# A change to a kernel

A Trainium2 kernel in raw Bass. Each change is traced through the code before it is run; then its result is given, and at the end why.

## The inputs

From the reference program:

~~~python
kernel_name = 'mk_adj_preln_d2_adj_r2_6a01e2'
_drawn_inputs = setup_inputs
def setup_inputs(seed: int=0):
    np.random.seed(seed)
    _w = jnp.asarray
    def _rec_inputs():
        import jax
        import jax.numpy as jnp
        _gk = jax.random.key(seed)
        x = -0.0005207 + 1.001 * jax.random.normal(jax.random.fold_in(_gk, 1), (8192, 128), jnp.float32)
        _a = jax.random.bernoulli(jax.random.fold_in(_gk, 2), 0.000488281, (8192, 8192))
        _a = jnp.logical_or(_a, jnp.swapaxes(_a, -1, -2))
        _a = jnp.logical_or(_a, jnp.eye(8192, dtype=bool))
        adj = _a.astype(jnp.int32)
        return (x, adj)
    x, adj = _rec_inputs()
    def _L0_gnn_setup():
        import jax, jax.numpy as jnp
        import numpy as np
        ALPHA = 0.2
        NEG_INF = -9000000000000000.0
        key = jax.random.key(seed)
        k1, k2, k3, k4 = jax.random.split(key, 4)
        N, F_in, F_out = (4096, 128, 128)
        x = jax.random.normal(k1, (N, F_in), dtype=jnp.float32)
        adj = jax.random.randint(k2, (N, N), 0, 2, dtype=jnp.int32)
        W = jax.random.normal(k3, (F_in, F_out), dtype=jnp.float32) * (1.0 / np.sqrt(F_in))
        a = jax.random.normal(k4, (2 * F_out, 1), dtype=jnp.float32) * 0.05
        return {'x': x, 'adj': adj, 'W': W, 'a': a}
    _L0_gnn_all = _L0_gnn_setup()
    _L0_gnn_in = {k: v for k, v in _L0_gnn_all.items() if k in ('W', 'a')}
    del _L0_gnn_all
    def _L1_gnn_setup():
        import math
        import jax, jax.numpy as jnp
        import numpy as np
        N = 4096
        F_IN = 128
        F_OUT = 128
        key = jax.random.key(seed)
        ks = jax.random.split(key, 9)
        s = 1.0 / math.sqrt(F_IN)
        return {'x': jax.random.normal(ks[0], (N, F_IN), dtype=jnp.float32), 'adj': jax.random.randint(ks[1], (N, N), 0, 2, dtype=jnp.int32), 'Wq': jax.random.uniform(ks[2], (F_OUT, F_IN), jnp.float32, -s, s), 'bq': jax.random.uniform(ks[3], (F_OUT,), jnp.float32, -s, s), 'Wk': jax.random.uniform(ks[4], (F_OUT, F_IN), jnp.float32, -s, s), 'bk': jax.random.uniform(ks[5], (F_OUT,), jnp.float32, -s, s), 'Wv': jax.random.uniform(ks[6], (F_OUT, F_IN), jnp.float32, -s, s), 'bv': jax.random.uniform(ks[7], (F_OUT,), jnp.float32, -s, s)}
    _L1_gnn_all = _L1_gnn_setup()
    _L1_gnn_in = {k: v for k, v in _L1_gnn_all.items() if k in ('Wq', 'bq', 'Wk', 'bk', 'Wv', 'bv')}
    del _L1_gnn_all
    return {'x': x, 'adj': adj, 'L0_gnn_W': _L0_gnn_in['W'], 'L0_gnn_a': _L0_gnn_in['a'], 'L1_gnn_Wq': _L1_gnn_in['Wq'], 'L1_gnn_bq': _L1_gnn_in['bq'], 'L1_gnn_Wk': _L1_gnn_in['Wk'], 'L1_gnn_bk': _L1_gnn_in['bk'], 'L1_gnn_Wv': _L1_gnn_in['Wv'], 'L1_gnn_bv': _L1_gnn_in['bv']}
def setup_inputs(seed=0):
    import zlib
    import numpy as np
    out = dict(_drawn_inputs(seed))
    spreads = {}
    factors = {'L1_gnn_Wq': 4.857, 'L1_gnn_bq': 8.0, 'L1_gnn_Wk': 4.468, 'L1_gnn_bk': 8.0}
    for name, (base, spread) in spreads.items():
        noise = np.random.default_rng([zlib.crc32(name.encode()), seed]).standard_normal(out[name].shape)
        drawn = base * np.exp(spread * noise) if base else spread * noise
        out[name] = jnp.asarray(drawn.astype(out[name].dtype))
    for name, factor in factors.items():
        out[name] = (out[name] * factor).astype(out[name].dtype)
    return out
~~~

## The kernel

This version passes the check below. Parts that the changes do not touch are left out, as marked.

~~~python
from contextlib import ExitStack
import concourse.bass as bass
from concourse import mybir
P = 128
F32 = mybir.dt.float32
F16 = mybir.dt.float16
BF16 = mybir.dt.bfloat16
I32 = mybir.dt.int32
U32 = mybir.dt.uint32
U16 = mybir.dt.uint16
ALU = mybir.AluOpType
ACT = mybir.ActivationFunctionType
AX = mybir.AxisListType
# ... lines 14 to 17 left out
PLACE = 64
# ... lines 19 to 22 left out
SLOTS = 24
REGULAR = 6
OVER = SLOTS - REGULAR
OWN = 1 + REGULAR
CHUNKS = 3
# ... lines 28 to 33 stand in the diff
WIDTH = 132
LISTED = 129
DEALT = 155
def two_layer_graph_attention(nc, x, adj, W, a, Wq, bq, Wk, bk, Wv, bv, out):
    N, D = x.shape
    assert D == P and N == SEGS * 512
    T = N // P
    G = T // GROUP
    SCALE = float(D) ** -0.5
    DE = D + 1
# ... lines 44 to 48 left out
    table1 = nc.dram_tensor("table1", [N + 1, D], F32, kind="Internal").ap()
    with ExitStack() as ctx:
        ARENA = 53000
        arena = ctx.enter_context(nc.sbuf_tensor("arena", [P, ARENA], F32))
        psum = ctx.enter_context(nc.psum_tensor("psum", [P, 8, 512], F32))
        sem = lambda name: ctx.enter_context(nc.semaphore(name))
        top = [0]
        def place(shape, dt=F32):
# ... lines 57 to 72 left out
        X = place([T, D])
        ident = place([P])
        ones = place([DE])
        bvrow = place([D])
        mix = place([2, DE])
        mix_bias = place([2, DE])
        mix_col = place([2])
        proj = place([2, D])
        obias = place([2, D])
        eps = place([1])
# ... lines 83 to 91 left out
        end_all = place([T])
        pre_all = place([T])
        idx_all = place([T, ROWS - 1], U32)
        slot_all = place([T, CHUNKS])
        pad_all = place([T, 1 + SLOTS], BF16)
        iota_q = place([CHUNKS])
        iota_over = place([OVER])
        iota16 = place([QCOLS], F16)
        mine = place([GROUP, QCOLS])
        from_end = place([QCOLS], F16)
        hot = place([GROUP, CHUNKS, OVER])
        pad = place([GROUP, 1 + SLOTS])
        idx_now = place([GROUP, ROWS - 1], U32)
        owned_list = place([GROUP, CHUNKS, DEALT])
        owned = owned_list[:, :, :, 0:P]
        early = top[0]
        Gt = place([GROUP, ROWS, WIDTH])
        weighted = place([CHUNKS, P])
        acc_sb = place([2, WIDTH])
        l10 = place([2, ROWS])
        slot_e = place([2, CHUNKS, OVER])
        S = place([2, 1 + SLOTS])
# ... lines 114 to 116 left out
        rinv = place([2, 1])
        pos = place([2, D])
        zexp = place([2, D])
        y = place([2, D])
        layers = top[0]
        top[0] = early
# ... lines 123 to 138 left out
        wh_rows = place([4, 2, WIDTH])
        assert top[0] <= early + (GROUP * ROWS - 1) * WIDTH
# ... lines 141 to 148 stand in the diff
        place16 = place([512], BF16)
# ... lines 150 to 174 left out
        m_root = place([GROUP])
# ... lines 176 to 187 stand in the diff
        mean_w = place([T])
# ... lines 189 to 211 left out
        bank = lambda n: psum[:, n, :]
        V = [bank(0), bank(1)]
        deal_ps = [bank(2 + k)[:, 0:CHUNKS * DEALT].rearrange("p (c k) -> p c k", c=CHUNKS) for k in range(2)]
        acc_ps = [bank(4), bank(5)]
        by_slot_ps = [bank(6)[:, 32 * k:32 * k + OVER] for k in range(2)]
        max_ps = [bank(6)[:, 64 + 8 * k:64 + 8 * k + CHUNKS] for k in range(2)]
        ends_ps = bank(7)[:, 0:2]
# ... lines 219 to 228 stand in the diff
        pool_consts = sem("pool_consts")
# ... lines 230 to 261 left out
        fe_done = sem("fe_done")
        mine_done = sem("mine_done")
        deal_done = sem("deal_done")
        pick_done = sem("pick_done")
        idx_done = sem("idx_done")
        idx_kept = sem("idx_kept")
        owned_done = sem("owned_done")
# ... lines 269 to 271 left out
        rows_in = [[sem(f"rows_in{k}{n}") for n in range(BATCHES)] for k in range(GROUP)]
        self_in = [sem(f"self_in{k}") for k in range(GROUP)]
        e_done = sem("e_done")
        score_done = sem("score_done")
        slot_e_done = sem("slot_e_done")
        scattered = sem("scattered")
        s_done = sem("s_done")
        max_done = sem("max_done")
# ... lines 280 to 282 left out
        weighted_done = sem("weighted_done")
        acc_done = sem("acc_done")
        chained = sem("chained")
        summed = sem("summed")
        rinv_done = sem("rinv_done")
        post_done = sem("post_done")
        y_done = sem("y_done")
        x_done = sem("x_done")
# ... lines 291 to 293 left out
        shift_done = sem("shift_done")
# ... lines 295 to 310 stand in the diff
        w_gap_done = sem("w_gap_done")
# ... lines 312 to 347 left out
        WCH = 512
        WCHUNKS = N // WCH
        PER_QUARTER = max(QUARTER // WCH, 1)
        WTILES = WCH // P
# ... lines 352 to 355 left out
        PAIRS = T // 2
        UNITS = T // 2
        def live(t, lag):
            return not isinstance(t, int) or 0 <= t - lag < T
        def at_least(eng, what, n):
            if not isinstance(n, int) or n > 0:
                eng.wait_ge(what, n)
        def unrolled(body, end):
            for g in range(end):
                body(g)
        def bodies(eng, body, lo, hi, end):
            for g in range(lo):
                body(g)
            with eng.Fori(lo, hi) as g:
                body(g)
            for g in range(hi, end):
                body(g)
# ... lines 373 to 381 left out
        one = lambda v: v.rearrange("p (o k) -> p o k", o=1)
        @block.sync
        def _(sp):
# ... lines 385 to 420 left out
            with sp.If(whole > 0):
# ... lines 422 to 425 left out
                for layer in range(2):
                    def load_whole(t, first):
                        for q in range(QUARTERS):
                            if layer or not first:
                                sp.wait_ge(w_adj_used[q], t + layer * T)
                            elif q == 0:
                                sp.wait_ge(w_x_again, 16)
                            sp.dma_start(wadj[:, q, :], adj[bass.ds(t * P, P), q * QUARTER:(q + 1) * QUARTER])\
                              .then_inc(w_adj_in[q], 16)
                    counted(sp, T, load_whole)
                sp.wait_ge(w_x_done, 2 * T)
                sp.dma_start(out_tiles, X[:, :, :]).then_inc(out_written, 16)
                sp.wait_ge(out_written, 16)
# ... lines 439 to 457 stand in the diff
            small = dict(channel_multiplier=0, allow_small_or_imprecise_dtypes=True)
            scratch_u, scratch_p, scratch_q = hT[:, 0, 0:P], h_rows.rearrange("p a b d -> p (a b d)"), mine[:, 0, :]
            nc.gpsimd.memset(ones[:, :], 1.0).then_inc(pool_consts, 1)
            pool.wait_ge(pool_consts, 1)
            nc.gpsimd.affine_select(out=ident[:, :], in_=ones[:, 0:P], compare_op=ALU.is_equal, fill=0.0, base=0,
                                    pattern=[[-1, P]], channel_multiplier=1).then_inc(pool_consts, 1)
            nc.gpsimd.affine_select(out=scratch_u, in_=ones[:, 0:P], compare_op=ALU.is_ge, fill=0.0, base=0,
                                    pattern=[[1, P]], channel_multiplier=-1).then_inc(pool_consts, 1)
            nc.gpsimd.memset(eps[:, :], EPS).then_inc(pool_consts, 1)
# ... lines 467 to 504 left out
            with pool.If(whole > 0):
                for layer in range(2):
                    with pool.Fori(0, WCHUNKS) as i:
                        pool.wait_ge(w_h_done, (i + 1) * WTILES + layer * T)
                        nc.gpsimd.tensor_copy(wH[:, bass.ds(i * WTILES, WTILES), :], wstage[:, :, :]).then_inc(w_h_kept, 1)
                    pool.wait_ge(w_ht_done, (layer + 1) * WCHUNKS)
                    def copy_rows(i, first):
                        if layer or not first:
                            pool.wait_ge(w_u_done, i + layer * T)
# ... lines 514 to 531 stand in the diff
            dve.wait_ge(consts_in, 16 * 9)
            dve.wait_ge(pool_consts, 15)
            nc.vector.tensor_scalar(spread[:, 0, :], ones[:, 0:D], bq_c, None, ALU.mult).then_inc(spread_done, 1)
            nc.vector.tensor_scalar(spread[:, 1, :], ones[:, 0:D], a2_c, None, ALU.mult).then_inc(spread_done, 1)
            nc.vector.tensor_copy(wk_bk[:, 0:D], wk_sb).then_inc(spread_done, 1)
            nc.vector.tensor_copy(wk_bk[:, D:DE], bk_c).then_inc(spread_done, 1)
            nc.vector.tensor_copy(ident16[:, :], ident[:, :]).then_inc(dve_consts, 1)
# ... lines 539 to 729 left out
            def spread_scores(tt, k, r):
                dve.wait_ge(score_done, tt + 1)
                nc.vector.tensor_tensor(slot_e[:, k, :, :], hot[:, r, :, :], cut_k(l10[:, k, OWN:ROWS], OVER), ALU.mult)\
                  .then_inc(slot_e_done, 1)
# ... lines 734 to 742 left out
            def maxima(tt, k, r):
                nc.vector.tensor_tensor(S[:, k, 0:OWN], l10[:, k, 0:OWN], pad[:, r, 0:OWN], ALU.add).then_inc(s_done, 1)
                dve.wait_ge(scattered, tt + 1)
                nc.vector.tensor_tensor(S[:, k, OWN:], by_slot_ps[k], pad[:, r, OWN:], ALU.add).then_inc(s_done, 1)
                dve.wait_ge(s_done, 2 * tt + 2)
                nc.vector.tensor_reduce(neg_max[:, k, :], S[:, k, :], AX.X, ALU.max, negate=True).then_inc(max_done, 1)
            def below(tt, k):
                dve.wait_ge(max_spread, tt + 1)
                nc.vector.tensor_tensor(gap[:, k, :], l10[:, k, OWN:ROWS], max_ps[k], ALU.add).then_inc(gap_done, 1)
            def weigh(tt, k, r):
                dve.wait_ge(p_done, 2 * tt + 2)
                dve.wait_ge(owned_done, tt + 1)
                nc.vector.tensor_tensor(weighted[:, :, :], owned[:, r, :, :], cut_k(p10[:, k, OWN:ROWS], P), ALU.mult)\
                  .then_inc(weighted_done, 1)
            def add_slot(tt, k, r, c, width):
                if c:
                    dve.wait_ge(chained, OWN * tt + c)
                    nc.vector.scalar_tensor_tensor(out=acc_sb[:, k, 0:width], in0=Gt[:, r, c, 0:width], scalar=p10[:, k, c:c + 1],
                                                   in1=acc_sb[:, k, 0:width], op0=ALU.mult, op1=ALU.add).then_inc(chained, 1)
                else:
                    nc.vector.tensor_scalar(acc_sb[:, k, 0:width], Gt[:, r, 0, 0:width], p10[:, k, 0:1], None, ALU.mult)\
                      .then_inc(chained, 1)
            def total(tt, k, width):
                dve.wait_ge(acc_done, tt + 1)
                dve.wait_ge(chained, OWN * (tt + 1))
                nc.vector.tensor_tensor(acc_sb[:, k, 0:width], acc_ps[k][:, 0:width], acc_sb[:, k, 0:width], ALU.add)\
                  .then_inc(summed, 1)
                dve.wait_ge(summed, tt + 1)
                nc.vector.reciprocal(rinv[:, k, :], acc_sb[:, k, width - 1:width]).then_inc(rinv_done, 1)
            def finish(w, tt, k):
                at = bass.ds(w, 1)
                at_least(dve, x_done, tt - 1)
                dve.wait_ge(post_done, tt + 1)
                nc.vector.scalar_tensor_tensor(out=y[:, k, :], in0=zexp[:, k, :], scalar=1.0, in1=pos[:, k, :],
                                               op0=ALU.min, op1=ALU.add).then_inc(y_done, 1)
                dve.wait_ge(y_done, tt + 1)
                nc.vector.scalar_tensor_tensor(out=X[:, at, :], in0=y[:, k:k + 1, :], scalar=-1.0, in1=X[:, at, :],
                                               op0=ALU.add, op1=ALU.add).then_inc(x_done, 1)
# ... lines 781 to 885 left out
            with dve.If(whole > 0):
# ... lines 887 to 907 left out
                for layer in range(2):
# ... lines 909 to 917 left out
                    with dve.Fori(0, T) as i:
# ... lines 919 to 950 left out
                        nc.vector.scalar_tensor_tensor(out=wz[:, :], in0=bank(5)[:, 0:D], scalar=wrrec[:, 0:1],
                                                       in1=obias[:, layer, :], op0=ALU.mult, op1=ALU.add).then_inc(w_z_done, 1)
                        dve.wait_ge(w_z_done, t + 1)
                        nc.vector.tensor_scalar(wzneg[:, :], wz[:, :], 0.0, None, ALU.min).then_inc(w_zneg_done, 1)
                        nc.vector.tensor_scalar(wzpos[:, :], wz[:, :], 0.0, -1.0, ALU.max, ALU.add).then_inc(w_zpos_done, 1)
                        dve.wait_ge(w_zexp_done, t + 1)
                        dve.wait_ge(w_zpos_done, t + 1)
                        nc.vector.tensor_tensor(wzpos[:, :], wzpos[:, :], wzexp[:, :], ALU.add).then_inc(w_y_done, 1)
                        dve.wait_ge(w_y_done, t + 1)
# ... lines 960 to 1023 stand in the diff
            act.dma_start(diag[:, :], flat[0:N * N:N + 1].rearrange("(t p) -> p t", p=P),
# ... lines 1025 to 1027 left out
            def read_quarter(tile, k, q, nth):
                act.wait_ge(adj_in[k][q], 16 * nth)
                nc.scalar.activation(mask[:, k, q * QUARTER:(q + 1) * QUARTER], adj_sb[:, k, q, :], ACT.Relu,
                                     accum_out=sum_all[:, bass.ds(tile, 1), q:q + 1].rearrange("p o c -> p (o c)"))\
                  .then_inc(mask_done, 1)
            def start_rows(i):
                at_least(act, h_turned, i - 1)
                for n in range(2):
                    m = 2 * i + n
                    nc.scalar.activation(h_rows[:, i % 2, n, :], X[:, m, :], ACT.Relu, bias=shift[:, m:m + 1],
                                         scale=rstd[:, m:m + 1]).then_inc(h_done, 1)
# ... lines 1039 to 1051 left out
            def prob_rows(tt, k):
                act.wait_ge(max_done, tt + 1)
                nc.scalar.activation(p10[:, k, 0:OWN], S[:, k, 0:OWN], ACT.Exp, bias=neg_max[:, k, :]).then_inc(p_done, 1)
            def prob_over(tt, k):
                act.wait_ge(gap_done, tt + 1)
                nc.scalar.activation(p10[:, k, OWN:ROWS], gap[:, k, :], ACT.Exp).then_inc(p_done, 1)
# ... lines 1058 to 1099 left out
            with act.If(whole > 0):
# ... lines 1101 to 1103 left out
                for layer in range(2):
# ... lines 1105 to 1117 left out
                    with act.Fori(0, T) as i:
# ... lines 1119 to 1123 left out
                        for c in range(WCHUNKS):
                            act.wait_ge(w_s_done, WCHUNKS * t + c + 1)
                            nc.scalar.activation(wS[:, c * WCH:(c + 1) * WCH], wpsS[c % 2], ACT.Identity,
                                                 bias=wcbias[:, 0:1], scale=1.0 if layer == 0 else SCALE).then_inc(w_s_moved, 1)
                        act.wait_ge(w_nmax_done, t + 1)
                        nc.scalar.activation(wS[:, :], wS[:, :], ACT.Exp, bias=wnmax[:, 0:1], accum_out=wrsum[:, 0:1])\
                          .then_inc(w_exp_done, 1)
                        for c in range(WCHUNKS):
# ... lines 1132 to 1134 left out
                            nc.scalar.activation(wPT[:, c % 2, :], wpsT[c % 2], ACT.Identity).then_inc(w_pt_done, 1)
# ... lines 1136 to 1168 stand in the diff
            pe.wait_ge(pool_consts, 15)
            nc.tensor.transpose(bank(2)[:, 0:D], w_sb, ident[:, :]).then_inc(w_turned, 1)
            nc.tensor.transpose(bank(2)[:, D:2 * D], wv_sb, ident[:, :]).then_inc(w_turned, 1)
# ... lines 1172 to 1209 left out
            def scatter(tt, k, r):
                pe.wait_ge(slot_e_done, tt + 1)
                pe.wait_ge(owned_done, tt + 1)
                for c in range(CHUNKS):
                    last = nc.tensor.matmul(by_slot_ps[k], owned[:, r, c, :], slot_e[:, k, c, :], start=(c == 0),
                                            stop=(c == CHUNKS - 1))
                last.then_inc(scattered, 1)
            def spread_max(tt, k, r):
                pe.wait_ge(max_done, tt + 1)
                for c in range(CHUNKS):
                    last = nc.tensor.matmul(max_ps[k][:, c:c + 1], mine[:, r, c * P:(c + 1) * P], neg_max[:, k, :],
                                            start=True, stop=True)
                last.then_inc(max_spread, 1)
            def sum_up(tt, k, r, width):
                pe.wait_ge(weighted_done, tt + 1)
                for c in range(CHUNKS):
                    last = nc.tensor.matmul(acc_ps[k][:, 0:width], weighted[:, c, :], Gt[:, r, OWN + c, 0:width],
                                            start=(c == 0), stop=(c == CHUNKS - 1))
                last.then_inc(acc_done, 1)
# ... lines 1229 to 1270 left out
            with pe.If(whole > 0):
                for layer in range(2):
# ... lines 1273 to 1283 left out
                    with pe.Fori(0, T) as i:
# ... lines 1285 to 1296 left out
                        def weigh(c):
                            pe.wait_ge(w_pt_done, WCHUNKS * t + c + 1)
                            for n in range(WTILES):
                                last = nc.tensor.matmul(bank(4)[:, 0:P], wH[:, c * WTILES + n, :],
                                                        wPT[:, c % 2, n * P:(n + 1) * P], start=(c == 0 and n == 0),
                                                        stop=(c == WCHUNKS - 1 and n == WTILES - 1))
                            last.then_inc(w_pt_used, 1)
                        for c in range(WCHUNKS):
                            if c >= 2:
                                pe.wait_ge(w_pt_done, WCHUNKS * t + c - 1)
                            for n in range(WTILES):
                                at = c * WCH + n * P
                                last = nc.tensor.transpose(wpsT[c % 2][:, n * P:(n + 1) * P], wS[:, at:at + P], ident[:, :])
                            last.then_inc(w_p_turned, 1)
                            if c >= 1:
                                weigh(c - 1)
                        weigh(WCHUNKS - 1)
                        pe.wait_ge(w_pt_used, WCHUNKS * t + WCHUNKS)
                        pe.sem_inc(w_a_done, 1)
                        pe.wait_ge(w_at_done, t + 1)
# ... lines 1317 to 1357 stand in the diff
    import numpy as _np
# ... lines 1359 to 1367 left out
    for i, (shape, dtype) in enumerate(_OUTS):
# ... lines 1369 to 1373 left out
~~~

## The check

Each version is built for the chip and then run in the instruction-level simulator with its race detector on. The run must end, and the outputs must be finite and agree with the reference within bounds. A version can fail by a data race, a semaphore race, a deadlock, NaN or inf, wrong values, a read of memory that it has not written, or a refusal by the build. The simulator fills memory that was never written with NaN and refuses most reads of bytes that still belong to an earlier tile.

## Change 1, to the kernel above

~~~diff
--- before.py
+++ after.py
@@ -28,6 +28,8 @@
 ROWS = OWN + CHUNKS
 QCOLS = CHUNKS * 128
 GROUP = 4
+RING = 5
+PLACES = 2 * CHUNKS
 BATCH = 3
 BATCHES = 3
 QUARTERS = 4
@@ -141,8 +143,10 @@
         zeros = Gt[0:1, GROUP - 1, ROWS - 1, :]
         top[0] = layers
         ident16 = place([P], BF16)
+        adj_at = top[0]
         adj_sb = place([2, QUARTERS, QUARTER], I32)
         mask = place([2, N], BF16)
+        adj_end = top[0]
         shifted = place([SEGS, P], BF16)
         upto = place([P], BF16)
         ones16 = place([P], BF16)
@@ -176,12 +180,39 @@
         m_sq = place([GROUP])
         m_rstd = place([GROUP])
         m_shift = place([GROUP])
-        top[0] = layers
-        h_col = place([2, P])
-        u_row = place([GROUP, DE + P])
-        prod = place([ROWS, DE])
-        accn = place([2, D])
-        accT = place([2, P])
+        top[0] = early
+        scored = place([2, ROWS, DE])
+        weighed = place([2, OWN, DE])
+        assert top[0] <= layers
+        top[0] = adj_at
+        rows = place([2 * RING, ROWS, WIDTH])
+        mine_of = place([4, 2, QCOLS])
+        from_end_of = place([2, QCOLS], F16)
+        hot_of = place([3, PLACES, OVER])
+        pad_of = place([4, 2, 1 + SLOTS])
+        minus = place([1])
+        assert top[0] <= adj_end
+        h_own = place([3, 2, D])
+        h_cols = place([2, P])
+        u_rows = place([2, 2, DE])
+        owner = place([3, PLACES, P])
+        l_rows = place([2, 2, OWN])
+        l_over = place([3, PLACES])
+        slot_l = place([PLACES, OVER])
+        scores = place([2, 2, 1 + SLOTS])
+        neg_top = place([2, 2])
+        gaps = place([PLACES])
+        p_rows = place([2, 2, OWN])
+        p_over = place([PLACES])
+        owner_p = place([PLACES, P])
+        slot_sum = place([2, 2, DE])
+        row_sum = place([2, 2, DE])
+        one_over = place([3, 2])
+        sum_col = place([2, P])
+        z = place([2, 2, D])
+        z_exp = place([2, 2, D])
+        x_less = place([2, 2, D])
+        z_x = place([2, D])
         top[0] = common
         stats_w = place([T, 6])
         gap_w = place([T])
@@ -219,10 +250,13 @@
         bad_ps = bank(7)[0:1, 104:105]
         own_ps = [bank(k)[:, 0:CHUNKS * P].rearrange("p (c q) -> p c q", c=CHUNKS) for k in range(2)]
         uq_ps = [bank(2 + k)[:, 0:CHUNKS * DE].rearrange("p (c d) -> p c d", c=CHUNKS) for k in range(2)]
-        h_col_ps = bank(7)[:, 0:P]
-        u_ps = bank(7)[:, 128:128 + DE]
-        accT_ps = [bank(4 + k)[:, 256:256 + P] for k in range(2)]
-        o_ps = [bank(4 + k)[:, 384:384 + D] for k in range(2)]
+        sum_ps = bank(4)[:, 0:2 * DE].rearrange("p (n d) -> p n d", n=2)
+        u_ps = bank(5)[:, 0:2 * DE].rearrange("p (n d) -> p n d", n=2)
+        h_cols_ps = bank(6)[:, 0:2 * P].rearrange("p (n q) -> p n q", n=2)
+        sum_col_ps = bank(6)[:, 2 * P:4 * P].rearrange("p (n q) -> p n q", n=2)
+        z_ps = bank(7)[:, 0:2 * D].rearrange("p (n d) -> p n d", n=2)
+        top_ps = bank(7)[:, 256:256 + PLACES]
+        slot_ps = bank(7)[:, 272:272 + 2 * OVER].rearrange("p (n k) -> p n k", n=2)
         consts_in = sem("consts_in")
         x_in = [sem(f"x_in{k}") for k in range(4)]
         diag_in = sem("diag_in")
@@ -295,16 +329,14 @@
         stage_done = sem("stage_done")
         table1_in = sem("table1_in")
         ones_in_rows = sem("ones_in_rows")
-        h_col_done = sem("h_col_done")
-        h_col_sb = sem("h_col_sb")
-        u_done = sem("u_done")
-        u_kept = sem("u_kept")
-        own_done = sem("own_done")
-        hot_done = sem("hot_done")
-        accn_done = sem("accn_done")
-        acc_turned = sem("acc_turned")
-        accT_done = sem("accT_done")
-        o_done = sem("o_done")
+        own_in = [sem(f"own_in{k}") for k in range(3)]
+        tensor_step = sem("tensor_step")
+        vector_read = sem("vector_read")
+        vector_half = sem("vector_half")
+        vector_step = sem("vector_step")
+        scalar_read = sem("scalar_read")
+        over_p_done = sem("over_p_done")
+        scalar_step = sem("scalar_step")
         out_written = sem("out_written")
         w_x_again = sem("w_x_again")
         w_stats_done = sem("w_stats_done")
@@ -439,19 +471,23 @@
             with sp.Else():
                 sp.wait_ge(table1_in, 16 * G)
                 def write_out(g):
-                    sp.wait_ge(x_done, T + (g + 1) * GROUP)
+                    sp.wait_ge(vector_step, 2 * g + 10)
                     sp.dma_start(out_tiles[:, bass.ds(g * GROUP, GROUP), :], X[:, bass.ds(g * GROUP, GROUP), :])\
                       .then_inc(out_written, 16)
-                def own_rows(g):
-                    for b in range(GROUP):
-                        t = g * GROUP + b
-                        sp.wait_ge(summed, T + t - 3)
-                        sp.dma_start(Gt[:, b, 0, 0:D], table1[bass.ds(t * P + 1, P), :]).then_inc(self_in[b], 16)
-                    if not isinstance(g, int) or g >= 2:
-                        write_out(g - 2)
-                bodies(sp, own_rows, 2, G, G)
-                write_out(G - 2)
-                write_out(G - 1)
+                def pair_rows(j):
+                    return table1[2 * j * P + 1:2 * (j + 1) * P + 1, :].rearrange("(n p) d -> p n d", n=2)
+                for j in range(3):
+                    sp.dma_start(h_own[:, j, :, :], pair_rows(j)).then_inc(own_in[j], 16)
+                for j in range(PAIRS):
+                    sp.wait_ge(tensor_step, j + 1)
+                    at_least(sp, vector_step, j)
+                    sp.dma_start(rows[:, 2 * (j % RING):2 * (j % RING) + 2, 0, 0:D], pair_rows(j)).then_inc(self_in[j % GROUP], 16)
+                    if j + 3 < PAIRS:
+                        sp.dma_start(h_own[:, j % 3, :, :], pair_rows(j + 3)).then_inc(own_in[j % 3], 16)
+                    if j % 2 == 0 and j >= 10:
+                        write_out(j // 2 - 5)
+                for g in range(PAIRS // 2 - 5, G):
+                    write_out(g)
                 sp.wait_ge(out_written, 16 * G)
         @block.gpsimd
         def _(pool):
@@ -514,18 +550,18 @@
                         nc.gpsimd.tensor_copy(wrows[:, :], wHT[:, bass.ds(i * P, P)]).then_inc(w_rows_done, 1)
                     counted(pool, T, copy_rows)
             with pool.Else():
-                pool.wait_ge(summed, T)
-                nc.gpsimd.memset(Gt[:, :, :, D:DE], 1.0).then_inc(ones_in_rows, 1)
+                nc.gpsimd.memset(rows[:, :, :, D:DE], 1.0).then_inc(ones_in_rows, 1)
                 pool.wait_ge(ones_in_rows, 1)
                 pool.wait_ge(table1_in, 16 * G)
                 for t in range(T):
-                    pool.wait_ge(summed, T + t - 3)
-                    pool.wait_ge(idx_done, T + t + 1)
+                    if t % 2 == 0:
+                        pool.wait_ge(tensor_step, t // 2 + 1)
+                        at_least(pool, vector_step, t // 2)
                     for c in range(ROWS - 1):
                         if c % BATCH == 0:
                             landed(BATCHES * (T + t) + c // BATCH - 2)
-                        pool.indirect_dma_start(Gt[:, t % GROUP, c + 1, 0:D], None, table1,
-                                                bass.IndirectOffsetOnAxis(idx_now[:, t % GROUP, c:c + 1], 0))\
+                        pool.indirect_dma_start(rows[:, t % (2 * RING), c + 1, 0:D], None, table1,
+                                                bass.IndirectOffsetOnAxis(idx_all[:, t, c:c + 1], 0))\
                             .then_inc(rows_in[t % GROUP][c // BATCH], 16)
         @block.vector
         def _(dve):
@@ -960,64 +996,107 @@
                         nc.vector.tensor_tensor(X[:, bass.ds(i, 1), :], X[:, bass.ds(i, 1), :],
                                                 wzpos.rearrange("p (o d) -> p o d", o=1), ALU.add).then_inc(w_x_done, 1)
             with dve.Else():
-                def publish(t, b):
-                    nc.vector.tensor_copy(idx_now[:, b:b + 1, :], idx_all[:, bass.ds(t, 1), :]).then_inc(idx_done, 1)
-                def prepare(t, b):
-                    at = bass.ds(t, 1)
-                    dve.wait_ge(mine_done, T + t)
-                    nc.vector.tensor_scalar(from_end[:, :], iota16[:, :], end_all[:, at], None, ALU.is_ge).then_inc(fe_done, 1)
-                    nc.vector.tensor_scalar(pad[:, b:b + 1, :], pad_all[:, at, :], 1.0, None, ALU.mult).then_inc(hot_done, 1)
-                    nc.vector.tensor_tensor(hot[:, b, :, :], one(iota_over).to_broadcast([P, CHUNKS, OVER]),
-                                            slot_all[:, at, :].rearrange("p o (c k) -> p (o c) k", k=1)
-                                            .to_broadcast([P, CHUNKS, OVER]), ALU.is_equal).then_inc(hot_done, 1)
-                    dve.wait_ge(fe_done, T + t + 1)
-                    nc.vector.scalar_tensor_tensor(out=mine[:, b, :], in0=iota16[:, :], scalar=pre_all[:, at],
-                                                   in1=from_end[:, :], op0=ALU.is_ge, op1=ALU.subtract).then_inc(mine_done, 1)
-                def keep_u(t, b):
-                    dve.wait_ge(u_done, t + 1)
-                    nc.vector.tensor_tensor(u_row[:, b, P:], u_ps, mix_bias[:, 1, :], ALU.add).then_inc(u_kept, 1)
-                def score1(u, b, k, n):
-                    for batch in range(BATCHES):
-                        dve.wait_ge(rows_in[b][batch], 16 * BATCH * n)
-                    dve.wait_ge(self_in[b], 16 * n)
-                    for c in range(OWN):
-                        nc.vector.scalar_tensor_tensor(out=prod[:, c, :], in0=Gt[:, b, c, 0:DE], scalar=SCALE, in1=u_row[:, b, P:],
-                                                       op0=ALU.mult, op1=ALU.mult, accum_out=l10[:, k, c:c + 1])
-                    dve.wait_ge(own_done, u + 1)
-                    for c in range(CHUNKS):
-                        ins = nc.vector.scalar_tensor_tensor(
-                            out=prod[:, OWN + c, :], in0=Gt[:, b, OWN + c, 0:DE], scalar=SCALE, in1=uq_ps[k][:, c, :],
-                            op0=ALU.mult, op1=ALU.mult, accum_out=l10[:, k, OWN + c:OWN + c + 1])
-                    ins.then_inc(score_done, 1)
-                    spread_scores(T + u, k, b)
-                def attend(g):
-                    for b in range(GROUP):
-                        t = g * GROUP + b
-                        r, k = (b - 2) % GROUP, b % 2
-                        back, m = (b - 3) % GROUP, (b - 3) % 2
-                        if live(t, -1):
-                            publish(t + 1, (b + 1) % GROUP)
-                        if live(t, 3):
-                            weigh(T + t - 3, m, back)
-                        if live(t, 1):
-                            keep_u(t - 1, (b - 1) % GROUP)
-                        if live(t, 2):
-                            score1(t - 2, r, k, G + g + (b - 2) // GROUP + 1)
-                        if live(t, 3):
+                cut = lambda w, k: w.rearrange("p (c o) -> p c o", o=1).to_broadcast([P, w.shape[1], k])
+                two = lambda w: w.rearrange("p (o k) -> p o k", o=1).to_broadcast([P, 2, w.shape[1]])
+                def in_range(p):
+                    return 0 <= p < PAIRS
+                nc.vector.tensor_scalar(minus[:, :], eps[:, :], 0.0, -1.0, ALU.mult, ALU.add)
+                for s in range(1, PAIRS + 9):
+                    dve.wait_ge(tensor_step, min(s, PAIRS + 7))
+                    if s >= 5:
+                        dve.wait_ge(scalar_step, min(s, PAIRS + 8) - 4)
+                    if in_range(s - 2):
+                        p = s - 2
+                        last = nc.vector.tensor_tensor(u_rows[:, p % 2, :, :], u_ps, two(mix_bias[:, 1, :]), ALU.add)
+                    if in_range(s - 3):
+                        p = s - 3
+                        for n in range(2):
+                            for batch in range(BATCHES):
+                                dve.wait_ge(rows_in[(2 * p + n) % GROUP][batch], 16 * BATCH * (G + (2 * p + n) // GROUP + 1))
+                        dve.wait_ge(self_in[p % GROUP], 16 * (G + p // GROUP + 1))
+                        for n in range(2):
+                            for c in range(CHUNKS):
+                                last = nc.vector.scalar_tensor_tensor(
+                                    out=scored[:, n, OWN + c, :], in0=rows[:, 2 * (p % RING) + n, OWN + c, 0:DE], scalar=SCALE,
+                                    in1=uq_ps[n][:, c, :], op0=ALU.mult, op1=ALU.mult,
+                                    accum_out=l_over[:, p % 3, CHUNKS * n + c:CHUNKS * n + c + 1])
+                    if in_range(s - 4):
+                        p = s - 4
+                        nc.vector.tensor_tensor(scores[:, p % 2, :, 0:OWN], l_rows[:, p % 2, :, :], pad_of[:, p % 4, :, 0:OWN], ALU.add)
+                        last = nc.vector.tensor_tensor(scores[:, p % 2, :, OWN:], slot_ps, pad_of[:, p % 4, :, OWN:], ALU.add)
+                    if in_range(s - 5):
+                        last = nc.vector.tensor_tensor(gaps[:, :], l_over[:, (s - 5) % 3, :], top_ps, ALU.add)
+                    if in_range(s - 6):
+                        p = s - 6
+                        dve.wait_ge(vector_step, s - 1)
+                        last = nc.vector.tensor_tensor(row_sum[:, p % 2, :, :], sum_ps, slot_sum[:, p % 2, :, :], ALU.add)
+                    if in_range(s - 8):
+                        p = s - 8
+                        for n in range(2):
+                            last = nc.vector.scalar_tensor_tensor(out=z[:, p % 2, n, :], in0=z_ps[:, n, :],
+                                                                  scalar=one_over[:, p % 3, n:n + 1], in1=obias[:, 1, :],
+                                                                  op0=ALU.mult, op1=ALU.add)
+                    if 2 <= s < PAIRS + 8:
+                        last.then_inc(vector_read, 1)
+                    if in_range(s - 3):
+                        p = s - 3
+                        for n in range(2):
                             for c in range(OWN):
-                                add_slot(T + t - 3, m, back, c, DE)
-                        if live(t, 2):
-                            maxima(T + t - 2, k, r)
-                        if live(t, 3):
-                            total(T + t - 3, m, DE)
-                        if live(t, 0):
-                            prepare(t, b)
-                        if live(t, 2):
-                            below(T + t - 2, k)
-                        if live(t, 4):
-                            finish(t - 4, T + t - 4, k)
-                publish(0, 0)
-                unrolled(attend, G + 1)
+                                nc.vector.scalar_tensor_tensor(
+                                    out=scored[:, n, c, :], in0=rows[:, 2 * (p % RING) + n, c, 0:DE], scalar=SCALE,
+                                    in1=u_rows[:, p % 2, n, :], op0=ALU.mult, op1=ALU.mult,
+                                    accum_out=l_rows[:, p % 2, n, c:c + 1])
+                    if 2 <= s < PAIRS + 8:
+                        dve.wait_ge(vector_read, s - 1)
+                    else:
+                        at_least(dve, vector_step, s - 1)
+                    if in_range(s - 4):
+                        p = s - 4
+                        nc.vector.tensor_reduce(neg_top[:, p % 2, :], scores[:, p % 2, :, :], AX.X, ALU.max, negate=True)\
+                          .then_inc(max_done, 1)
+                    if in_range(s - 3):
+                        p = s - 3
+                        nc.vector.tensor_tensor(slot_l[:, :, :], hot_of[:, p % 3, :, :], cut(l_over[:, p % 3, :], OVER), ALU.mult)\
+                          .then_inc(slot_e_done, 1)
+                    if in_range(s - 6):
+                        p = s - 6
+                        nc.vector.reciprocal(one_over[:, p % 3, :], row_sum[:, p % 2, :, D])
+                    if in_range(s - 5):
+                        p = s - 5
+                        dve.wait_ge(over_p_done, s - 4)
+                        nc.vector.tensor_tensor(owner_p[:, :, :], owner[:, p % 3, :, :], cut(p_over[:, :], P), ALU.mult)\
+                          .then_inc(weighted_done, 1)
+                        for n in range(2):
+                            last = nc.vector.tensor_tensor(weighed[:, n, :, :], rows[:, 2 * (p % RING) + n, 0:OWN, 0:DE],
+                                                           cut(p_rows[:, p % 2, n, :], DE), ALU.mult)
+                    if in_range(s - 9):
+                        p = s - 9
+                        last = nc.vector.scalar_tensor_tensor(out=z_x[:, :, :], in0=z[:, p % 2, :, :], scalar=0.0,
+                                                              in1=x_less[:, p % 2, :, :], op0=ALU.max, op1=ALU.add)
+                    if in_range(s - 1):
+                        p = s - 1
+                        nc.vector.tensor_tensor(hot_of[:, p % 3, :, :], one(iota_over).to_broadcast([P, PLACES, OVER]),
+                                                cut(slot_all[:, 2 * p:2 * p + 2, :].rearrange("p n c -> p (n c)"), OVER), ALU.is_equal)
+                        nc.vector.tensor_scalar(pad_of[:, p % 4, :, :], pad_all[:, 2 * p:2 * p + 2, :], 1.0, None, ALU.mult)
+                        for n in range(2):
+                            last = nc.vector.tensor_scalar(from_end_of[:, n, :], iota16[:, :], end_all[:, 2 * p + n:2 * p + n + 1],
+                                                           None, ALU.is_ge)
+                    last.then_inc(vector_half, 1)
+                    dve.wait_ge(vector_half, s)
+                    if in_range(s - 5):
+                        p = s - 5
+                        last = nc.vector.tensor_reduce(slot_sum[:, p % 2, :, :], weighed.rearrange("p n c d -> p n d c"), AX.X, ALU.add)
+                    if in_range(s - 1):
+                        p = s - 1
+                        for n in range(2):
+                            last = nc.vector.scalar_tensor_tensor(out=mine_of[:, p % 4, n, :], in0=iota16[:, :],
+                                                                  scalar=pre_all[:, 2 * p + n:2 * p + n + 1],
+                                                                  in1=from_end_of[:, n, :], op0=ALU.is_ge, op1=ALU.subtract)
+                    if in_range(s - 9):
+                        p = s - 9
+                        last = nc.vector.scalar_tensor_tensor(out=X[:, 2 * p:2 * p + 2, :], in0=z_exp[:, p % 2, :, :], scalar=1.0,
+                                                              in1=z_x[:, :, :], op0=ALU.min, op1=ALU.add)
+                    last.then_inc(vector_step, 1)
         @block.scalar
         def _(act):
             flat = adj.rearrange("n m -> (n m)")
@@ -1136,33 +1215,36 @@
                         act.wait_ge(w_zneg_done, t + 1)
                         nc.scalar.activation(wzexp[:, :], wzneg[:, :], ACT.Exp).then_inc(w_zexp_done, 1)
             with act.Else():
-                def attend(g):
-                    for b in range(GROUP):
-                        t = g * GROUP + b
-                        k = b % 2
-                        if live(t, 4):
-                            act.wait_ge(rinv_done, T + t - 3)
-                            nc.scalar.activation(accn[:, k, :], acc_sb[:, k, 0:D], ACT.Identity, scale=rinv[:, k, :])\
-                              .then_inc(accn_done, 1)
-                        if live(t, 1):
-                            act.wait_ge(own_done, t)
-                            nc.scalar.activation(owned[:, (b - 1) % GROUP, :, :], own_ps[(b - 1) % 2], ACT.Identity)\
-                              .then_inc(owned_done, 1)
-                        if live(t, 0):
-                            act.wait_ge(h_col_done, t + 1)
-                            nc.scalar.activation(h_col[:, b % 2, :], h_col_ps, ACT.Identity).then_inc(h_col_sb, 1)
-                        if live(t, 4):
-                            act.wait_ge(acc_turned, t - 3)
-                            nc.scalar.activation(accT[:, k, :], accT_ps[k], ACT.Identity).then_inc(accT_done, 1)
-                        if live(t, 2):
-                            prob_rows(T + t - 2, k)
-                        if live(t, 4):
-                            act.wait_ge(o_done, t - 3)
-                            nc.scalar.activation(pos[:, k, :], o_ps[k], ACT.Relu)
-                            nc.scalar.activation(zexp[:, k, :], o_ps[k], ACT.Exp).then_inc(post_done, 1)
-                        if live(t, 2):
-                            prob_over(T + t - 2, k)
-                unrolled(attend, G + 1)
+                def in_range(p):
+                    return 0 <= p < PAIRS
+                for s in range(1, PAIRS + 8):
+                    act.wait_ge(tensor_step, s)
+                    if in_range(s - 1):
+                        last = nc.scalar.activation(h_cols[:, :, :], h_cols_ps, ACT.Identity)
+                    if in_range(s - 7):
+                        last = nc.scalar.activation(sum_col[:, :, :], sum_col_ps, ACT.Identity)
+                    if in_range(s - 3):
+                        p = s - 3
+                        for n in range(2):
+                            last = nc.scalar.activation(owner[:, p % 3, CHUNKS * n:CHUNKS * (n + 1), :], own_ps[n], ACT.Identity)
+                    if s < PAIRS + 7:
+                        last.then_inc(scalar_read, 1)
+                    if 2 <= s:
+                        act.wait_ge(vector_read, s - 1)
+                    if in_range(s - 5):
+                        nc.scalar.activation(p_over[:, :], gaps[:, :], ACT.Exp).then_inc(over_p_done, 1)
+                    if in_range(s - 8):
+                        p = s - 8
+                        nc.scalar.activation(x_less[:, p % 2, :, :], X[:, 2 * p:2 * p + 2, :], ACT.Identity, bias=minus[:, :])
+                        last = nc.scalar.activation(z_exp[:, p % 2, :, :], z[:, p % 2, :, :], ACT.Exp)
+                    if in_range(s - 4):
+                        p = s - 4
+                        act.wait_ge(max_done, T + s - 3)
+                        for n in range(2):
+                            last = nc.scalar.activation(p_rows[:, p % 2, n, :], scores[:, p % 2, n, 0:OWN], ACT.Exp,
+                                                        bias=neg_top[:, p % 2, n:n + 1])
+                    if s >= 4:
+                        last.then_inc(scalar_step, 1)
         @block.tensor
         def _(pe):
             pe.wait_ge(consts_in, 16 * 9)
@@ -1317,41 +1399,55 @@
                         nc.tensor.matmul(bank(5)[:, 0:D], wAT[:, :], proj[:, layer, :], start=True, stop=True)\
                           .then_inc(w_o_done, 1)
             with pe.Else():
-                def attend(g):
-                    for b in range(GROUP):
-                        t = g * GROUP + b
-                        r, k = (b - 2) % GROUP, b % 2
-                        if live(t, 3):
-                            at_least(pe, post_done, T + t - 4)
-                            sum_up(T + t - 3, (b - 3) % 2, (b - 3) % GROUP, DE)
-                        if live(t, 4):
-                            pe.wait_ge(accn_done, t - 3)
-                            nc.tensor.transpose(accT_ps[k], accn[:, k, :], ident[:, :]).then_inc(acc_turned, 1)
-                        if live(t, 1):
-                            j, m = (b - 1) % GROUP, (b - 1) % 2
-                            pe.wait_ge(mine_done, T + t)
-                            pe.wait_ge(u_kept, t)
+                def in_range(p):
+                    return 0 <= p < PAIRS
+                for s in range(PAIRS + 7):
+                    at_least(pe, vector_read, s - 1)
+                    at_least(pe, scalar_read, s)
+                    if in_range(s - 1):
+                        for n in range(2):
+                            last = nc.tensor.matmul(u_ps[:, n, :], h_cols[:, n, :], mix[:, 1, :], start=True, stop=True)
+                    if in_range(s - 7):
+                        for n in range(2):
+                            last = nc.tensor.matmul(z_ps[:, n, :], sum_col[:, n, :], proj[:, 1, :], start=True, stop=True)
+                    if in_range(s - 6):
+                        for n in range(2):
+                            last = nc.tensor.transpose(sum_col_ps[:, n, :], row_sum[:, (s - 6) % 2, n, 0:D], ident[:, :])
+                    if in_range(s):
+                        pe.wait_ge(own_in[s % 3], 16 * (s // 3 + 1))
+                        for n in range(2):
+                            last = nc.tensor.transpose(h_cols_ps[:, n, :], h_own[:, s % 3, n, :], ident[:, :])
+                    if in_range(s - 2):
+                        p = s - 2
+                        for n in range(2):
                             for c in range(CHUNKS):
-                                mine_c = mine[:, j, c * P:(c + 1) * P]
-                                nc.tensor.matmul(own_ps[m][:, c, :], mine_c, ident[:, :], start=True, stop=True)
-                                last = nc.tensor.matmul(uq_ps[m][:, c, :], mine_c, u_row[:, j, P:], start=True, stop=True)
-                            last.then_inc(own_done, 1)
-                        if live(t, 0):
-                            pe.wait_ge(self_in[b], 16 * (G + g + 1))
-                            at_least(pe, u_kept, t)
-                            nc.tensor.transpose(h_col_ps, Gt[:, b, 0, 0:D], ident[:, :]).then_inc(h_col_done, 1)
-                        if live(t, 2):
-                            scatter(T + t - 2, k, r)
-                        if live(t, 4):
-                            pe.wait_ge(accT_done, t - 3)
-                            nc.tensor.matmul(o_ps[k], accT[:, k, :], proj[:, 1, :], start=True, stop=False)
-                            nc.tensor.matmul(o_ps[k], ones[0:1, 0:P], bvrow[0:1, :], start=False, stop=True).then_inc(o_done, 1)
-                        if live(t, 0):
-                            pe.wait_ge(h_col_sb, t + 1)
-                            nc.tensor.matmul(u_ps, h_col[:, b % 2, :], mix[:, 1, :], start=True, stop=True).then_inc(u_done, 1)
-                        if live(t, 2):
-                            spread_max(T + t - 2, k, r)
-                unrolled(attend, G + 1)
+                                mine_c = mine_of[:, p % 4, n, c * P:(c + 1) * P]
+                                nc.tensor.matmul(own_ps[n][:, c, :], mine_c, ident[:, :], start=True, stop=True)
+                                last = nc.tensor.matmul(uq_ps[n][:, c, :], mine_c, u_rows[:, p % 2, n, :], start=True, stop=True)
+                    if in_range(s - 4):
+                        p = s - 4
+                        pe.wait_ge(max_done, T + s - 3)
+                        for n in range(2):
+                            for c in range(CHUNKS):
+                                last = nc.tensor.matmul(top_ps[:, CHUNKS * n + c:CHUNKS * n + c + 1],
+                                                        mine_of[:, p % 4, n, c * P:(c + 1) * P], neg_top[:, p % 2, n:n + 1],
+                                                        start=True, stop=True)
+                    if in_range(s - 3):
+                        p = s - 3
+                        pe.wait_ge(slot_e_done, T + s - 2)
+                        for n in range(2):
+                            for c in range(CHUNKS):
+                                last = nc.tensor.matmul(slot_ps[:, n, :], owner[:, p % 3, CHUNKS * n + c, :],
+                                                        slot_l[:, CHUNKS * n + c, :], start=(c == 0), stop=(c == CHUNKS - 1))
+                    if in_range(s - 5):
+                        p = s - 5
+                        pe.wait_ge(weighted_done, T + s - 4)
+                        for n in range(2):
+                            for c in range(CHUNKS):
+                                last = nc.tensor.matmul(sum_ps[:, n, :], owner_p[:, CHUNKS * n + c, :],
+                                                        rows[:, 2 * (p % RING) + n, OWN + c, 0:DE],
+                                                        start=(c == 0), stop=(c == CHUNKS - 1))
+                    last.then_inc(tensor_step, 1)
 _INS = ['x', 'adj', 'L0_gnn_W', 'L0_gnn_a', 'L1_gnn_Wq', 'L1_gnn_bq', 'L1_gnn_Wk', 'L1_gnn_bk', 'L1_gnn_Wv', 'L1_gnn_bv']
 _OUTS = [((8192, 128), 'float32')]
 def kernel(**inputs):
~~~

### Trace

1. The diff in order.
 - Constants: RING = 5, PLACES = 6.
 - Arena: `adj_at`/`adj_end` around `adj_sb` and `mask`. `scored` and `weighed` go over `Gt`. `rows`, `mine_of`, `hot_of` and the rest start at `adj_at`.
 - PSUM: `sum_ps` bank 4, `u_ps` bank 5, `h_cols_ps`/`sum_col_ps` bank 6, `z_ps`/`top_ps`/`slot_ps` bank 7.
 - Semaphores: ten removed, ten added.
 - sync: loads of `h_own` and row 0, and `write_out`. gpsimd: memset of the ones column, gathers by `idx_all`.
 - vector, scalar, tensor: layer 1 becomes a pipeline over pairs with step counters.

2. Space. After `minus`, `h_own` continues from there, not from `adj_end`. `rows` is 10*10*132 = 13200 words, `mine_of` 3072, `from_end_of` 384, `hot_of` 324, `pad_of` 200, `minus` 2: 17182, below the 16384+8192 = 24576 of `adj_sb` and `mask`. `h_own` to `z_x` adds 768+256+516+2304+28+18+108+100+4+6+28+6+768+516+516+6+256+512+512+512+256 = 7996, so 25178. That passes `adj_end` by 602 words, inside `shifted` (1024 words), which the old layout already held. `scored`+`weighed` = 2580+1806 = 4386, below the Gt block alone (5280). Both asserts hold.

3. First writes over old tenants. gpsimd's memset lost `pool.wait_ge(summed, T)` but now writes `rows`, over `adj_sb`. Could an adjacency read still be open? The branch depends on `whole`, which needs every tile examined; how it reaches gpsimd is left out. sync writes `h_own` only after `table1_in` 16*G, which follows layer 0. DVE's first `scored` write is at s=3, behind tensor_step, which rests on `own_in`.

4. PE step counts. PE s=0..38 increments `tensor_step` to 39. DVE s=1..40 waits min(s,39). `vector_read` rises for s=2..39, so it is s-1 after DVE step s. PE step s waits vector_read s-1 (at most 37) and scalar_read s (at most 38; act increments for s=1..38). Act step s waits tensor_step s and vector_read s-1. No wait names a later step.

5. Waits inside a step s. DVE's `max_done` is T+s-3 (p=s-4), awaited by act and PE at the same s. `slot_e_done` T+s-2 (p=s-3) and `weighted_done` T+s-4 (p=s-5) match too. Could DVE and act block each other? DVE waits `over_p_done` s-4; act issues p_over after vector_read s-1 and before its own max_done wait, and DVE issues both increments before that wait. `scalar_step` at act step s is s-3; DVE asks min(s,40)-4, act step s-1; last 36 equals act's total at s=39. No cycle.

6. Is `last` always fresh? vector_half: s=1..32 take from_end, s=33..40 take z_x. vector_step: mine_of or X. scalar_read at s=38 takes sum_col (p=31). scalar_step at s=39 takes z_exp (p=31). PE at s=38 takes z_ps. Each increment sits on a current instruction.

7. PSUM. Everything DVE reads (u, uq, slot, top, sum, z) precedes its vector_read increment; everything act reads (h_cols, sum_col, own) precedes scalar_read. PE step s writes only after both, and the readers return after tensor_step s+1. By the Trainium skill's PSUM page different engines must not meet in one bank and quadrant; the steps keep PE away from readers, and banks 6, 0, 1 have only act as reader, the rest only DVE. The accumulating groups in banks 4 and 7 finish n=0 before n=1 starts, so a cleared written bit cannot spoil an open sum. Widths: uq 387, bank 7 up to 308, all below 512.

8. DVE read-after-write without a wait is unsafe by the Trainium skill's VectorE page, so these are checked. u_rows (p+2), then vector_read before p+3. l_rows at p+3 is before vector_half, waited before p+4. scores to neg_top: vector_read wait between. l_over to slot_l: same. slot_sum (after half, p+5) to row_sum: `dve.wait_ge(vector_step, s - 1)`. row_sum to reciprocal: vector_read. weighed to slot_sum and from_end to mine_of: vector_half. z_x to X: vector_half. All separated.

9. Buffer reuse. mine_of (4): last read by PE at p+4, rewritten at DVE p+5 after tensor_step p+5. owner (3): read by DVE at p+5 and, through owner_p, PE p+5 waits weighted_done; act rewrites at p+6 after tensor_step p+6. p_rows: read at DVE p+5, rewritten at act p+6 after DVE's p+6 read. gaps: act reads at p+5, DVE p+6 waits scalar_step p+2, act step p+5. x_less: read DVE p+9, rewritten act p+10 after vector_read p+9. h_own: j+3 follows tensor_step j+1.

10. Row ring. Pair j lands in slot j%5 after tensor_step j+1 and vector_step j. Pair j-5 is last read by PE and DVE in step j. Covered for sync, and for gpsimd by `t // 2 + 1` and `t // 2`. The memset column D is disjoint from 0:D and precedes the gathers by ones_in_rows, so reading column D after rows_in is ordered.

11. Can increments of `rows_in[t % 4]` from t and t+4 mix? Tile t+4 (pair p+2) may start at vector_step p+2, before DVE waits for pair p at step p+3. But `landed(BATCHES * (T + t) + c // BATCH - 2)` precedes each batch; its body is left out, yet its index suggests all but the two latest batches must have landed, so tile t is full before t+4 posts. The value DVE waits for would then belong to tile t only. self_in: pair j+4 needs vector_step j+4, after the wait at step j+3. own_in is likewise consumed first.

12. Output. write_out(g) waits 2g+10, and pair 2g+1 finishes at DVE step 2g+10. j=10..30 gives g=0..10, then 11..15; g=15 needs 40, the total.

13. Values. `z = z_ps * one_over + obias[1]`, then max(z,0)+(x-1)+min(exp z,1): ELU plus residual. The old path added `bvrow` by matmul; the new one reads `obias`, whose writer is left out. It lies beside the shared constants `proj` and `mix_bias`, not in the region after `common`. If only the whole branch wrote it, this would be a read of memory that was never written; the printed lines do not show that. Unowned places have zero owner columns, so p_over there drops out. Operands: each DVE op has one PSUM tensor at most, gpsimd none.

14. Forecast: a pass. The riskiest new access is the gather of pair p+2 beside the unread count of pair p; `landed` is what closes it. Residual risks are the unseen writer of `obias` and the unseen ordering of the early memset.

Verdict before the run: it passes the check (chance of passing: 77 in 100).

### Result

The version passed the check. It also gave the right result on a Trainium2 chip.

## Why change 1 passed

A near version failed with a data race:

~~~text
RaceCondition: Single-core race (core 0)
WRITE(arena) without proper synchronization with prior op READ(arena) which is DVE instruction #5375, but this WRITE is only synchronized with DVE instructions through #5374.
Prior Instruction I-14366 : DVE TensorScalarPtr wait:S[vector_half]>=39 out=[dt.float32@arena_set+7680:[[53000, 128], [1, 256]]] in=[dt.float32@arena_set+46910:[[53000, 128], [1, 256]], 1, dt.float32@arena_set+47934:[[53000, 128], [1, 256]]] op0=AluOpType.min reverse0=False op1=AluOpType.add reverse1=False apply_transpose=False is_tensor_scalar_addr=False is_scalar_tensor_tensor=True is_tensor_tensor_scan=False negate_second_output=False  update:S[vector_step]++1
[cut]
~~~

From that version to this one:

~~~diff
--- before.py
+++ after.py
@@ -1049,4 +1049,6 @@
                     if 2 <= s < PAIRS + 8:
                         dve.wait_ge(vector_read, s - 1)
+                    else:
+                        at_least(dve, vector_step, s - 1)
                     if in_range(s - 4):
                         p = s - 4
~~~

The place where the near version broke is the drain step of the vector loop. `z_x` is one buffer, rewritten every step from s=9 while the previous step's closing write of `X` reads it.

For s=10 to 39, `dve.wait_ge(vector_read, s - 1)` stands between them. It waits for an increment by an instruction of the same step, later on the Vector queue than that read. At s=40 (PAIRS + 8) nothing increments `vector_read`, so that branch is skipped. The waits on `tensor_step` 39 and `scalar_step` 36 do not cover the step-39 read.

The added `at_least(dve, vector_step, s - 1)` waits for 39, the count posted by that very instruction.

The near version lacks only this line. Its message names the reader: wait `vector_half`>=39, output at offset 7680 = 60*128, so pair 30 at s=39. Its inputs lie 1024 words apart, as `z_exp` (512, from slot 0) and `x_less` (512) put `z_x`. The message as printed does not show the write, but after step 39 only the `z_x` update for pair 31, at s=40, still writes anything that this instruction read. It is ordered "only" through #5374, one short of #5375. The rule, that a Vector write must be synchronized with Vector's own earlier read, comes from the message together with the repair, which only makes Vector wait for Vector's own count.

The trace in hindsight. The forecast was right, but the deciding line was not reached. Step 8 closed `z_x` to `X` as a read after a write, "vector_half"; neither it nor step 9 took the opposite direction, the next step's write of `z_x` after that read, and the `else` wait at s=40 was not examined. Step 6 saw that `z_x` is written through s=40, yet drew nothing from it. No conclusion of a step is false; step 7's "all below 512" is loose, since `sum_col_ps` fills bank 6 to exactly 512 columns, which still fits.

Steps 3, 11 and 13 rested on left-out lines: the ordering of the early memset, the body of `landed`, and the writer of `obias`. The pass shows that none of these failed in the run checked, while the bodies remain unprinted. Step 14 named the gather as riskiest; the near run puts the fault in the drain step instead.

To carry over. In a software pipeline whose waits are conditional on the step, check the steps where the usual wait is skipped: for each single buffer still rewritten there, find the wait that covers the previous step's read, even on the same engine.
